# A change to a kernel

A Trainium2 kernel in raw Bass. Each change is traced through the code before it is run; then its result is given, and at the end why.

## The inputs

From the reference program:

~~~python
kernel_name = 'mk_sandwich_d1_jaxref_r4_687e42'
~~~

The reference program's inputs, by name, type and shape:

~~~text
L0_attn_x: float32 [8, 512, 256]
L0_attn_W_in: float32 [1088, 256]
L0_attn_dw_weight: float32 [512, 4]
L0_attn_dw_bias: float32 [512]
L0_attn_W_bc: float32 [4096, 512]
L0_attn_W_out: float32 [256, 512]
L0_attn_skip: float32 [512]
L0_attn_A_log: float32 [32, 32]
L0_attn_dt_bias: float32 [32]
L0_ffn_W1: float32 [1024, 256]
L0_ffn_b1: float32 [1024]
L0_ffn_W2: float32 [256, 1024]
L0_ffn_b2: float32 [256]
~~~

## The kernel

This version passes the check below. Parts that the changes do not touch are left out, as marked.

~~~python
from contextlib import ExitStack
import concourse.bass as bass
from concourse import mybir
F32 = mybir.dt.float32
ALU = mybir.AluOpType
ACT = mybir.ActivationFunctionType
AX = mybir.AxisListType
P = 128
B, T, D = 8, 512, 256
TT = T // P
KD = D // P
DI = 512
KI = DI // P
H, N, DH = 32, 32, 16
HP = P // N
HG = H // HP
NJ = 4
# ... lines 18 to 20 left out
C = 64
NC = T // C
# ... lines 23 to 29 left out
    def __init__(self, ctx, nc, name, per, step=1, credited=True):
        self.sem, self.per, self.step = ctx.enter_context(nc.semaphore(name)), per, step
        self.given = per if credited else 0
    def at(self, b, item):
        return (b * self.per + self.given + item + 1) * self.step
class Own:
    def __init__(self, sem):
        self.sem, self.n = sem, 0
    def one(self):
        self.n += 1
        return 1
# ... lines 41 to 44 left out
def project(nc, a, dram):
    with ExitStack() as ctx:
        def sb(name, shape):
            return ctx.enter_context(nc.sbuf_tensor(name, shape, F32))
        def sem(name):
            return ctx.enter_context(nc.semaphore(name))
        ident = sb("p_ident", [P, P])
        w_in = sb("w_in", [P, KD, 2 * DI + 2 * H])
# ... lines 53 to 71 left out
        ez, ek, lz, w, dt, kd, zero, e_inv, n_alpha, beta = (
            sb(name, [P, P]) for name in ("ez", "ek", "lz", "w", "dt", "kd", "zero", "e_inv", "n_alpha", "beta"))
        gd = sb("gd", [P, P])
# ... lines 75 to 77 left out
        ps_x = [ctx.enter_context(nc.psum_tensor(f"ps_x{k}", [P, T], F32)) for k in range(KD)]
        BANKS = 3
        ps_w = [ctx.enter_context(nc.psum_tensor(f"ps_w{k}", [P, T], F32)) for k in range(BANKS)]
        ps_l = ctx.enter_context(nc.psum_tensor("ps_l", [P, T], F32))
        ps_u = [ctx.enter_context(nc.psum_tensor(f"ps_u{k}", [P, T], F32)) for k in range(2)]
        def sig(name, per, step=1, credited=True):
            return Signal(ctx, nc, "p_" + name, per, step, credited)
# ... lines 85 to 96 left out
        compact_in = sig("compact_in", 2, 16)
# ... lines 98 to 102 left out
        conv_ready = sig("conv_ready", KI)
        val_ready = sig("val_ready", KI)
        svg_ready = sig("svg_ready", KI)
# ... lines 106 to 112 stand in the diff
        u_stored = sig("u_stored", 1, 16)
        own_dve = sem("p_own_dve")
        with nc.Block() as block:
            @block.sync
            def _(sp):
                for dst, src in ((ident, a["ident"]), (taps, a["taps"]), (dw_bias, a["dw_bias"]),
                                 (skip, a["skip"]), (dt_bias, a["dt_bias"])):
                    sp.dma_start(dst.ap(), src).then_inc(consts_in, 16)
                sp.dma_start(w_in.ap(), a["w_inT"].rearrange("(k p) o -> p k o", p=P)).then_inc(consts_in, 16)
                for s in (compact_in, steps_stored, val_stored, gate_stored, svg_stored, u_stored):
                    sp.sem_inc(s.sem, s.given * s.step)
                with sp.Fori(0, B) as b:
                    sp.wait_ge(logit_ready.sem, logit_ready.at(b, 0))
                    for n in range(2):
                        sp.dma_start(compact[:, n, :], logits[n * H:(n + 1) * H, :].rearrange("h (c t) -> h c t", c=TT)
                                     ).then_inc(compact_in.sem, compact_in.step)
                    sp.wait_ge(gate_ready.sem, gate_ready.at(b, KI - 1))
                    sp.dma_start(dram["gateT"][b], gate.ap()).then_inc(gate_stored.sem, gate_stored.step)
# ... lines 131 to 139 stand in the diff
                    sp.wait_ge(svg_ready.sem, svg_ready.at(b, KI - 1))
                    sp.dma_start(dram["svgT"][b], svg.ap()).then_inc(svg_stored.sem, svg_stored.step)
                    sp.wait_ge(u_ready.sem, u_ready.at(b, TT - 1))
                    sp.dma_start(dram["u"][b], u.ap()).then_inc(u_stored.sem, u_stored.step)
                for s in (steps_stored, val_stored, gate_stored, svg_stored, u_stored):
                    sp.wait_ge(s.sem, s.at(B - 1, s.per - 1))
# ... lines 146 to 151 left out
            def _(pe):
# ... lines 153 to 155 left out
                def transpose_xn(b):
                    pe.wait_ge(xn_ready.sem, xn_ready.at(b, TT - 1))
                    pe.wait_ge(xnT_ready.sem, xnT_ready.at(b, -1))
                    for k in range(KD):
                        for t in range(TT):
                            mm = pe.transpose(ps_x[k][:, t * P:(t + 1) * P], xn[:, t, k * P:(k + 1) * P], ident.ap())
                    mm.then_inc(xT_made.sem, xT_made.step)
                def tile(b, i):
# ... lines 164 to 170 left out
                    for k in range(KD):
                        mm = pe.matmul(ps_w[i % BANKS].ap(), w_in[:, k, col:col + P], xnT[:, k, :],
                                       start=(k == 0), stop=(k == KD - 1))
                    mm.then_inc(tile_made.sem, tile_made.step)
                def body(b, last):
                    pe.wait_ge(xnT_ready.sem, xnT_ready.at(b, KD - 1))
                    pe.wait_ge(logit_ready.sem, logit_ready.at(b, -1))
                    for k in range(KD):
                        mm = pe.matmul(ps_l[0:2 * H, :], w_in[:, k, 2 * DI:2 * DI + 2 * H], xnT[:, k, :],
# ... lines 180 to 186 left out
                    for t in range(TT):
                        pe.wait_ge(val_ready.sem, val_ready.at(b, KI - 1))
                        pe.wait_ge(u_ready.sem, u_ready.at(b, t - 2))
                        for k in range(KI):
                            mm = pe.transpose(ps_u[t % 2][:, k * P:(k + 1) * P], val[:, k, t * P:(t + 1) * P], ident.ap())
# ... lines 192 to 244 left out
            def _(dve):
# ... lines 246 to 270 left out
                def convolve(b, taps_):
                    for k in taps_:
                        for i in range(KI):
                            if k == 0:
                                dve.wait_ge(vraw_ready.sem, vraw_ready.at(b, i))
                            src = vraw[:, i, k:k + T]
# ... lines 277 to 279 left out
                            else:
                                ins = dve.scalar_tensor_tensor(out=conv[:, i, :], in0=src, scalar=taps[:, i, k:k + 1],
# ... lines 282 to 344 left out
def mix(nc, a, dram):
    LAST = HG - 1
    HALF = HG // 2
    SEG = NJ * HP * T // P
    STEPS = C // HALF
    with ExitStack() as ctx:
        def sb(name, shape):
            return ctx.enter_context(nc.sbuf_tensor("m_" + name, shape, F32))
        def ps(name):
            return ctx.enter_context(nc.psum_tensor("m_ps_" + name, [P, T], F32))
        def sem(name):
            return ctx.enter_context(nc.semaphore("m_" + name))
        def sig(name, per, step=1, credited=True):
            return Signal(ctx, nc, "m_" + name, per, step, credited)
        ident = sb("ident", [P, P])
        head_sum = sb("head_sum", [P, N])
        causal = sb("causal", [P, C])
        carry = sb("carry", [P, NC, C])
# ... lines 363 to 370 stand in the diff
        valT = sb("valT", [P, KI, T])
        u = sb("u", [P, 2, TT, HP * DH])
        raw = [sb(f"raw{s}", [P, NJ, T]) for s in range(2)]
        sq = sb("sq", [P, 2, T])
        scale = sb("scale", [P, NJ, T])
# ... lines 376 to 387 stand in the diff
        V = sb("V", [P, 2, DH])
        end = sb("end", [P, 2, NC])
        coef = sb("coef", [P, 2, 2, NC])
# ... lines 391 to 393 left out
        ps_g = ctx.enter_context(nc.psum_tensor("m_ps_g", [P, HP, T], F32))
        ps_y = ps("y")
        def ps_dX(c):
            col = PAIRS * C + c // 2 * 2 * DH
            return ps_g[:, 2 + c % 2, col:col + 2 * DH].rearrange("p (r d) -> p r d", r=2)
        consts_in = sem("consts_in")
        const_set = sem("const_set")
        w_in = [sig(f"w_in{j}", HG, 16) for j in range(NJ)]
# ... lines 402 to 412 stand in the diff
        sum_ready = sig("sum_ready", HG)
        det_ready = sig("det_ready", HG)
        a_made = sig("a_made", HG * NJ)
        raw_ready = sig("raw_ready", HG * NJ)
        sq_ready = sig("sq_ready", HG * NJ)
        sums_made = sig("sums_made", HG * NJ)
        norm_ready = sig("norm_ready", HG)
        rows_ready = sig("rows_ready", HG)
        compact_in = sig("compact_in", HG * NJ, 16)
        rows_stored = sig("rows_stored", HG, 16)
        scale_in = sig("scale_in", HG * HP, 16)
        scaled = sig("scaled", HG)
        raw_used = sig("raw_used", HG)
        k_ready = sig("k_ready", HG)
        q_ready = sig("q_ready", HG)
        g_made = sig("g_made", HG)
        g_ready = sig("g_ready", HG * 2)
        kT_made = sig("kT_made", HG * 2)
        kT_ready = sig("kT_ready", HG * 2)
        dX_made = sig("dX_made", HG)
        dX_ready = sig("dX_ready", HG)
        passed, sp_passed = sem("passed"), sem("sp_passed")
        even_outputs = sig("even_outputs", HG)
        coef_ready = sig("coef_ready", HG)
        X_ready = sig("X_ready", HG * (NC - 1))
        y_made = sig("y_made", HG)
        y_ready = sig("y_ready", HG)
        y_stored = sig("y_stored", HG * HP, 16)
        steps_dve, own_dve = sem("steps_dve"), sem("own_dve")
# ... lines 442 to 450 stand in the diff
            @block.sync
            def _(sp):
                for dst, name in ((ident, "ident"), (head_sum, "head_sum"), (A, "a_log")):
                    sp.dma_start(dst.ap(), a[name]).then_inc(consts_in, 16)
# ... lines 455 to 461 stand in the diff
                    return dram[name][b].rearrange("(g h) t -> h g t", h=HP)[h, groups]
                def load_u(b, group):
                    heads_of_group = slice(group * HP * DH, (group + 1) * HP * DH)
                    sp.dma_start(u[:, group % 2], dram["u"][b][:, :, heads_of_group]
# ... lines 466 to 480 stand in the diff
                def load_gd(b, group):
                    d = gd_in[group % 2]
                    for h in range(HP):
                        sp.dma_start(det[group % 2][h * N:(h + 1) * N, :],
                                     spread(dram["gd"][b, group * HP + h])).then_inc(d.sem, d.step)
                def load_factor(b, group):
                    for j, name in enumerate(("beta", "dt", "e_inv")):
                        src = dram[name][b, group * HP:(group + 1) * HP, :].rearrange("h (s t) -> (h s) t", t=SEG)
                        sp.dma_start(factor[j * N:(j + 1) * N, :], src).then_inc(factor_in.sem, factor_in.step)
                def compact_norms(b, group):
                    sp.wait_ge(norm_ready.sem, norm_ready.at(b, group))
                    for j in range(NJ):
                        sp.dma_start(compact[j * N:(j + 1) * N, :],
                                     rows_[j * N:j * N + HP, :].rearrange("h (s t) -> h s t", t=SEG)
                                     ).then_inc(compact_in.sem, compact_in.step)
                def spread_scales(b, group, u_):
                    sp.wait_ge(rows_ready.sem, rows_ready.at(b, group))
                    sp.dma_start(dram["norm"][u_].rearrange("r (s t) -> (r s) t", t=SEG),
# ... lines 499 to 511 stand in the diff
                    load_val(0, kt)
                sp.wait_ge(const_set, 5)
# ... lines 514 to 523 stand in the diff
                load_factor(0, 1)
                def body(b, last):
# ... lines 526 to 535 stand in the diff
                                        sp.wait_ge(val_used[kt].sem, val_used[kt].at(b, 0))
                                    else:
                                        sp.wait_ge(a_made.sem, a_made.at(b, HG * NJ - 1))
                                    load_val(b + 1, kt)
                        if ahead:
                            compact_norms(b, group + 1)
                            spread_scales(b, group + 1, (group + 1) % 2)
                            sp.wait_ge(y_made.sem, y_made.at(b, group - 1))
# ... lines 544 to 553 left out
            def _(pe):
# ... lines 555 to 558 left out
                def product(b, group, j, parts):
                    for kt in parts:
# ... lines 561 to 565 left out
                        mm = pe.matmul(ps_a[j % 2].ap(), w_bc[:, j, kt, :], valT[:, kt, :],
# ... lines 567 to 571 left out
                def sum_squares(b, group, j):
                    pe.wait_ge(sq_ready.sem, sq_ready.at(b, group * NJ + j))
                    pe.wait_ge(norm_ready.sem, norm_ready.at(b, group - 1))
                    pe.matmul(ps_s[j * N:(j + 1) * N, :], head_sum.ap(), sq[:, j % 2, :],
                              start=True, stop=True, skip_group_check=True).then_inc(sums_made.sem, sums_made.step)
                def rows_of(c):
                    return slice(c % 2 * C, (c % 2 + 1) * C)
                def scores(s, c):
                    cols, into = slice(c * C, (c + 1) * C), slice(c // 2 * C, (c // 2 + 1) * C)
# ... lines 581 to 587 stand in the diff
                def chunk_states(s, c):
                    for part in range(2):
                        for h in range(HP):
                            heads = slice(c // 2 * P + h * N, c // 2 * P + (h + 1) * N)
                            mm = pe.matmul(ps_dX(c)[h * N:(h + 1) * N, part, :], kT[rows_of(c), part, heads],
                                           u[rows_of(c), s, c // 2, h * DH:(h + 1) * DH], start=True, stop=True,
                                           skip_group_check=True)
# ... lines 595 to 607 stand in the diff
                    if ahead:
                        product(b, group + 2, 0, (0, 1, 2))
                    pe.wait_ge(kT_ready.sem, kT_ready.at(b, group * 2 + 1))
                    pe.wait_ge(u_in[s].sem, u_in[s].at(b, group // 2))
                    pe.sem_inc(passed, 1)
                    for c in range(NC - 1):
# ... lines 614 to 625 left out
                def inner_outputs(s, odd):
                    for c in range(odd, NC, 2):
                        for h in range(HP):
                            mm = pe.matmul(ps_y[h * N:h * N + DH, c * C:(c + 1) * C],
# ... lines 630 to 633 left out
                def outer_outputs(s, c):
                    cols = slice(c * C, (c + 1) * C)
                    for part in range(2):
                        for h in range(HP):
                            heads = slice(h * N, (h + 1) * N)
# ... lines 639 to 667 left out
                def body(b, last):
                    for group in range(HG):
                        outputs(b, group, not (last and group >= LAST - 1))
                        if not (last and group == LAST):
                            transpose_k(b, group + 1)
                            inner(b, group + 1, not (last and group >= LAST - 2))
# ... lines 674 to 680 stand in the diff
                act.wait_ge(const_set, 5)
                own_a = sem("own_act")
                act.activation(A.ap(), A.ap(), ACT.Exp).then_inc(own_a, 1)
# ... lines 684 to 693 stand in the diff
                        act.wait_ge(raw_used.sem, raw_used.at(b, group - 2))
                    act.wait_ge(a_made.sem, a_made.at(b, group * NJ + j))
                    act.wait_ge(sums_made.sem, sums_made.at(b, group * NJ + j - 2))
                    act.activation(sq[:, j % 2, :], ps_a[j % 2].ap(), ACT.Square).then_inc(sq_ready.sem, sq_ready.step)
                    act.activation(raw[s][:, j, :], ps_a[j % 2].ap(), ACT.Copy).then_inc(raw_ready.sem, raw_ready.step)
                    if loads:
                        act.dma_start(w_bc[:, j, :, :].rearrange("p k m -> p (k m)"),
                                      a["w_bcT"][(group + 1) % HG, j]).then_inc(w_in[j].sem, w_in[j].step)
                def norms(b, group):
                    act.wait_ge(sums_made.sem, sums_made.at(b, group * NJ + NJ - 1))
                    act.wait_ge(compact_in.sem, compact_in.at(b, group * NJ - 1))
                    act.activation(rows_.ap(), ps_s.ap(), ACT.Sqrt).then_inc(norm_ready.sem, norm_ready.step)
                def copy_kT(b, group):
# ... lines 707 to 712 stand in the diff
                    act.wait_ge(X_ready.sem, X_ready.at(b, group * (NC - 1) - 1))
                    for odd in range(2):
                        count = NC // 2 - odd
                        ins = act.activation(dX[:, odd:NC - 1:2].rearrange("p c r d -> p c (r d)"),
                                             ps_g[:, 2 + odd, PAIRS * C:PAIRS * C + count * 2 * DH
                                                  ].rearrange("p (c e) -> p c e", c=count), ACT.Copy)
                    ins.then_inc(dX_ready.sem, dX_ready.step)
# ... lines 720 to 727 left out
                def det_log(b, group):
                    s = group % 2
                    act.wait_ge(gd_in[s].sem, gd_in[s].at(b, (group // 2 + 1) * HP - 1))
                    act.activation(det[s].ap(), det[s].ap(), ACT.Ln, bias=one[:, :],
                                   scale=nA[:, group % HG:group % HG + 1]).then_inc(log_ready.sem, log_ready.step)
                def det_inverse(b, group):
                    act.wait_ge(sum_ready.sem, sum_ready.at(b, group))
# ... lines 735 to 748 stand in the diff
                copy_kT(0, 0)
                copy_dX(0, 0)
                evacuate(0, 2, 0)
                det_log(0, 1)
# ... lines 753 to 758 stand in the diff
                        more = not (last and group >= LAST - 1)
                        here = not (last and group == LAST)
                        ahead = not (last and group >= LAST - 2)
# ... lines 762 to 767 stand in the diff
                        if here:
                            copy_dX(b, unit)
                        if ahead:
# ... lines 771 to 785 stand in the diff
            def _(dve):
                for s in (stepped, sum_ready, rows_ready, scaled, raw_used, k_ready, q_ready, g_ready,
                          coef_ready, X_ready):
                    dve.sem_inc(s.sem, s.given * s.step)
# ... lines 790 to 794 left out
                own = Own(own_dve)
                dve.wait_ge(const_set, 5)
# ... lines 797 to 828 stand in the diff
                    before = steps.n
# ... lines 830 to 840 stand in the diff
                    dve.wait_ge(log_ready.sem, log_ready.at(b, group))
                    dve.tensor_tensor_scan(det[group % 2].ap(), carry.ap().rearrange("p c t -> p (c t)"),
                                           det[group % 2].ap(), 0.0, ALU.mult, ALU.add).then_inc(sum_ready.sem, sum_ready.step)
# ... lines 844 to 868 left out
                def body(b, last):
                    for group in range(HG):
                        s = group % 2
                        r4 = raw[s]
                        psi_b, half, slot = (b, 1, group) if group < HALF else (b + 1, 0, group - HALF)
# ... lines 874 to 876 left out
                        def advance(n):
                            nonlocal done
                            n = min(n, end_at - done)
                            if n and done == 0:
                                start_psi(psi_b, half)
                            step_psi(psi_b, half, done, done + n)
                            done += n
                        dve.wait_ge(scale_in.sem, scale_in.at(b, (group + 1) * HP - 1))
                        dve.wait_ge(raw_ready.sem, raw_ready.at(b, group * NJ + 1))
                        dve.tensor_tensor(r4[:, 0:2, :], r4[:, 0:2, :], scale[:, 0:2, :], ALU.mult).then_inc(own.sem, own.one())
                        b_scaled = own.n
                        advance(1)
# ... lines 889 to 921 stand in the diff
                        dve.wait_ge(raw_used.sem, raw_used.at(b, group))
                        dve.tensor_tensor(q[s][:, 0, :], kt[:, 1, :], q[s][:, 0, :], ALU.subtract).then_inc(own.sem, own.one())
                        advance(1)
                        dve.tensor_tensor(q[s][:, 1, :], q[s][:, 1, :], kt[:, 0, :], ALU.subtract).then_inc(q_ready.sem, q_ready.step)
                        det_end = chunks(det[s].ap())[:, :, C - 1]
                        dve.wait_ge(e_end_in.sem, e_end_in.at(b, HP - 1))
                        dve.tensor_tensor(end.ap(), det_end.unsqueeze(1).to_broadcast([P, 2, NC]), e_end[:, :, group, :],
                                          ALU.mult).then_inc(own.sem, own.one())
# ... lines 930 to 936 stand in the diff
                        if not (last and group == LAST):
                            scales(b, group + 1, advance)
                        dve.wait_ge(y_made.sem, y_made.at(b, group - 1))
                        dve.wait_ge(dX_ready.sem, dX_ready.at(b, group))
                        dve.wait_ge(coef_ready.sem, coef_ready.at(b, group))
                        dve.wait_ge(y_made.sem, y_made.at(b, group - 1))
                        for c in range(NC - 1):
# ... lines 944 to 948 left out
                            into = V.ap() if c else dX[:, 0]
                            dve.tensor_tensor(cross.ap(), coef[:, :, :, c].unsqueeze(3).to_broadcast([P, 2, 2, DH]),
                                              into.unsqueeze(1).to_broadcast([P, 2, 2, DH]), ALU.mult).then_inc(own.sem, own.one())
                            cross_made = own.n
                            advance(1)
                            dve.wait_ge(own.sem, cross_made)
                            flat = cross.ap().rearrange("p o i d -> p (o i) d")
# ... lines 956 to 961 stand in the diff
                            dve.tensor_tensor(g[:, heads, :].rearrange("p h (c t) -> p h c t", c=PAIRS),
                                              ps_g[:, heads, 0:PAIRS * C].rearrange("p h (c t) -> p h c t", c=PAIRS),
# ... lines 964 to 971 stand in the diff
def ffn(nc, a, dram, out):
    F32R = mybir.dt.float32r
    with ExitStack() as ctx:
        def sb(name, shape, dt=F32):
            return ctx.enter_context(nc.sbuf_tensor("f_" + name, shape, dt))
        def sem(name):
            return ctx.enter_context(nc.semaphore("f_" + name))
        def sig(name, per, step=1, credited=True):
            return Signal(ctx, nc, "f_" + name, per, step, credited)
        ident = sb("ident", [P, P])
# ... lines 982 to 993 left out
        half = sb("half", [P, 2])
# ... lines 995 to 1014 left out
        ps_o = [ctx.enter_context(nc.psum_tensor(f"f_ps_o{k}", [P, 2, D], F32)) for k in range(2)]
        ps_x = [ctx.enter_context(nc.psum_tensor(f"f_ps_x{k}", [P, T], F32)) for k in range(KD)]
        ps_h = [ctx.enter_context(nc.psum_tensor(f"f_ps_h{k}", [P, T], F32)) for k in range(2)]
        ps_2 = [ctx.enter_context(nc.psum_tensor(f"f_ps_2{k}", [P, 2, D], F32)) for k in range(2)]
# ... lines 1019 to 1055 left out
        with nc.Block() as block:
# ... lines 1057 to 1206 left out
            def _(dve):
# ... lines 1208 to 1219 left out
                def normalise(dst, src, n, count=None):
                    for t in range(TT):
                        ins = dve.tensor_scalar(dst[:, t, :], src(t), mv[n][:, t, 0:1], rstd[n][:, t:t + 1],
# ... lines 1223 to 1276 left out
                def body(b, s, i, left):
# ... lines 1278 to 1290 left out
                    for half_ in range(2):
                        ins = dve.tensor_tensor(o2[:, 2 * half_:2 * half_ + 2, :], ps_2[half_].ap(),
# ... lines 1293 to 1303 left out
                    dve.tensor_tensor(res.ap(), x1[s].ap(), o2.ap(), ALU.add).then_inc(res_ready.sem, res_ready.step)
                    dve.wait_ge(own.sem, own.n)
                    dve.sem_clear(own.sem)
                    own.n = 0
                rows(dve, body)
def build(nc, a, out):
# ... lines 1310 to 1316 stand in the diff
        "norm": scratch("norm", 2, NJ * HP, T), "yT": scratch("yT", B, HG, HP * DH, T),
    }
    project(nc, a, dram)
    mix(nc, a, dram)
    ffn(nc, a, dram, out)
_OUTS = [((B, T, D), "float32")]
def kernel(L0_attn_x, L0_attn_W_in, L0_attn_dw_weight, L0_attn_dw_bias, L0_attn_W_bc, L0_attn_W_out, L0_attn_skip,
# ... lines 1324 to 1330 left out
    w_in = np.asarray(L0_attn_W_in)
    steps = w_in[2 * DI:].reshape(H, 2, D)
# ... lines 1333 to 1357 left out
~~~

## The check

Each version is built for the chip and then run in the instruction-level simulator with its race detector on. The run must end, and the outputs must be finite and agree with the reference within bounds. A version can fail by a data race, a semaphore race, a deadlock, NaN or inf, wrong values, a read of memory that it has not written, or a refusal by the build. The simulator fills memory that was never written with NaN and refuses most reads of bytes that still belong to an earlier tile.

## Change 1, to the kernel above

~~~diff
--- before.py
+++ after.py
@@ -106,7 +106,7 @@
         steps_ready = sig("steps_ready", 1)
         u_made = sig("u_made", TT)
         u_ready = sig("u_ready", TT)
-        steps_stored = sig("steps_stored", 6, 16)
+        steps_stored = sig("steps_stored", 7, 16)
         val_stored = sig("val_stored", 1, 16)
         gate_stored = sig("gate_stored", 1, 16)
         svg_stored = sig("svg_stored", 1, 16)
@@ -131,9 +131,10 @@
                     sp.wait_ge(val_ready.sem, val_ready.at(b, KI - 1))
                     sp.dma_start(dram["valT"][b], val.ap()).then_inc(val_stored.sem, val_stored.step)
                     sp.wait_ge(steps_ready.sem, steps_ready.at(b, 0))
-                    for name, src in (("n_alpha", n_alpha.ap()), ("beta", beta.ap()), ("dt", dt.ap()),
-                                      ("e_inv", e_inv.ap()), ("gd", gd.ap())):
-                        sp.dma_start(dram[name][b].rearrange("h (c t) -> (h c) t", c=TT), src
+                    for dst, src in ((dram["shear"][b, 1], n_alpha.ap()), (dram["shear"][b, 0], beta.ap()),
+                                     (dram["beta"][b], beta.ap()), (dram["dt"][b], dt.ap()),
+                                     (dram["e_inv"][b], e_inv.ap()), (dram["gd"][b], gd.ap())):
+                        sp.dma_start(dst.rearrange("h (c t) -> (h c) t", c=TT), src
                                      ).then_inc(steps_stored.sem, steps_stored.step)
                     sp.dma_start(dram["e_end"][b].rearrange("h (c o) -> (h c) o", o=2), e_last.ap()
                                  ).then_inc(steps_stored.sem, steps_stored.step)
@@ -363,8 +364,10 @@
         A = sb("A", [P, HG])
         nA = sb("nA", [P, HG])
         one = sb("one", [P, 1])
-        psi = sb("psi", [P, 2, 2, HG, NC, C + 1])
-        shear = sb("shear", [P, 2, HG, T])
+        psi = sb("psi", [P, 2, C + 1, 2, 2, HALF * NC])
+        psi_g = sb("psi_g", [P, 2, 2, NC, C + 1])
+        shear = sb("shear", [P, 2, C, 2, HALF * NC])
+        stage = sb("stage", [P, 2, T])
         prod = sb("prod", [P, 2, 2, HALF * NC])
         e_end = sb("e_end", [P, 2, HG, NC])
         w_bc = sb("w_bc", [P, NJ, KI, P])
@@ -376,12 +379,12 @@
         rows_ = sb("rows", [P, T])
         compact = sb("compact", [P, SEG])
         factor = sb("factor", [P, SEG])
-        k = [sb(f"k{s}", [P, 2, T]) for s in range(2)]
+        k = sb("k", [P, 2, T])
         q = [sb(f"q{s}", [P, 2, T]) for s in range(2)]
         det = [sb(f"det{s}", [P, T]) for s in range(2)]
-        kt = sb("kt", [P, 2, T])
+        kt = scale[:, 0:2, :]
+        kT = scale[:, 2:4, :]
         g = sb("g", [P, HP, PAIRS * C])
-        kT = sb("kT", [P, 2, T])
         dX = sb("dX", [P, NC - 1, 2, DH])
         X = sb("X", [P, NC - 1, 2, DH])
         cross = sb("cross", [P, 2, 2, DH])
@@ -402,11 +405,11 @@
         val_in = [sig(f"val_in{kt}", 1, 16) for kt in range(KI)]
         val_used = [sig(f"val_used{kt}", 1) for kt in range(KI - 1)]
         u_in = [sig(f"u_in{s}", HG // 2, 16) for s in range(2)]
-        n_alpha_in = [sig(f"n_alpha_in{n}", HP, 16) for n in range(2)]
-        beta_in = [sig(f"beta_in{n}", HP, 16) for n in range(HG)]
+        shear_in = sig("shear_in", HG * HP, 16)
         e_end_in = sig("e_end_in", HP, 16)
         factor_in = sig("factor_in", 3 * HG, 16)
-        beta_scaled = sig("beta_scaled", HG)
+        shear_ready = sig("shear_ready", HG)
+        psi_ready = sig("psi_ready", HG)
         stepped = sig("stepped", 2)
         gd_in = [sig(f"gd_in{s}", HG // 2 * HP, 16) for s in range(2)]
         log_ready = sig("log_ready", HG)
@@ -442,9 +445,10 @@
         def chunks(v):
             return v.rearrange("p (c t) -> p c t", c=NC)
         def by_chunk(v):
-            return v.ap().rearrange("p r (c t) -> p r c t", c=NC)
+            return v.rearrange("p r (c t) -> p r c t", c=NC)
         def over_rows_of(v):
             return chunks(v).unsqueeze(1).to_broadcast([P, 2, NC, C])
+        first_stage = [raw[s][:, 2 * n:2 * n + 2, :] for s in range(2) for n in range(2)]
         def spread(src, parts=N):
             return src.unsqueeze(0).to_broadcast([parts, *src.shape])
         with nc.Block() as block:
@@ -455,7 +459,7 @@
                 for odd in range(2):
                     half = slice(odd * C, (odd + 1) * C)
                     sp.dma_start(causal[half, :], a["causal"][half, half]).then_inc(consts_in, 16)
-                for s in (*w_in, *val_in, *u_in, *n_alpha_in, *beta_in, *gd_in, e_end_in, factor_in, compact_in, rows_stored,
+                for s in (*w_in, *val_in, *u_in, *gd_in, shear_in, e_end_in, factor_in, compact_in, rows_stored,
                           scale_in):
                     sp.sem_inc(s.sem, s.given * s.step)
                 def heads(name, b, h, groups):
@@ -466,15 +470,10 @@
                                  ).then_inc(u_in[group % 2].sem, u_in[group % 2].step)
                 def load_val(b, kt):
                     sp.dma_start(valT[:, kt, :], dram["valT"][b][:, kt, :]).then_inc(val_in[kt].sem, val_in[kt].step)
-                def load_n_alpha(b, half):
-                    groups = slice(half * HALF, (half + 1) * HALF)
+                def load_shear(b, group, dst):
                     for h in range(HP):
-                        sp.dma_start(shear[h * N:(h + 1) * N, 1, groups, :],
-                                     spread(heads("n_alpha", b, h, groups))).then_inc(n_alpha_in[half].sem, n_alpha_in[half].step)
-                def load_beta(b, group):
-                    for h in range(HP):
-                        sp.dma_start(shear[h * N:(h + 1) * N, 0, group, :],
-                                                           spread(dram["beta"][b, group * HP + h])).then_inc(beta_in[group].sem, beta_in[group].step)
+                        sp.dma_start(dst[h * N:(h + 1) * N], spread(dram["shear"][b][:, group * HP + h, :])
+                                     ).then_inc(shear_in.sem, shear_in.step)
                 def load_e_end(b):
                     for h in range(HP):
                         sp.dma_start(e_end[h * N:(h + 1) * N, 0, :, :], spread(heads("e_end", b, h, slice(0, HG)))).then_inc(e_end_in.sem, e_end_in.step)
@@ -499,13 +498,14 @@
                                  compact.ap()).then_inc(rows_stored.sem, rows_stored.step)
                     sp.wait_ge(rows_stored.sem, rows_stored.at(b, group))
                     sp.sem_inc(sp_passed, 1)
-                    sp.wait_ge(scaled.sem, scaled.at(b, group - 1))
+                    sp.wait_ge(q_ready.sem, q_ready.at(b, group - 1))
+                    sp.sem_inc(sp_passed, 1)
+                    sp.wait_ge(dX_made.sem, dX_made.at(b, group - 1))
                     for h in range(HP):
                         src = dram["norm"][u_].rearrange("(j h) t -> h j t", h=HP)[h]
                         sp.dma_start(scale[h * N:(h + 1) * N, :, :], spread(src)).then_inc(scale_in.sem, scale_in.step)
-                load_n_alpha(0, 0)
                 for group in range(HALF):
-                    load_beta(0, group)
+                    load_shear(0, group, first_stage[group])
                 for j in range(NJ):
                     sp.dma_start(w_bc[:, j, :, :].rearrange("p k m -> p (k m)"), a["w_bcT"][0, j]).then_inc(w_in[j].sem, w_in[j].step)
                 for kt in range(KI):
@@ -514,10 +514,10 @@
                 load_factor(0, 0)
                 load_gd(0, 0)
                 load_gd(0, 1)
-                load_n_alpha(0, 1)
+                load_e_end(0)
                 for group in range(HALF, HG):
-                    load_beta(0, group)
-                load_e_end(0)
+                    sp.wait_ge(shear_ready.sem, shear_ready.at(0, group - 1 if group > HALF else -1))
+                    load_shear(0, group, stage)
                 load_u(0, 0)
                 compact_norms(0, 0)
                 spread_scales(0, 0, 0)
@@ -526,10 +526,8 @@
                     for group in range(HG):
                         ahead = not (last and group == LAST)
                         if not last:
-                            if group % HALF == 0:
-                                sp.wait_ge(stepped.sem, stepped.at(b, group // HALF))
-                                load_n_alpha(b + 1, group // HALF)
-                            load_beta(b + 1, group)
+                            sp.wait_ge(shear_ready.sem, shear_ready.at(b, HG - 1 if group == 0 else HG + group - 1))
+                            load_shear(b + 1, group, stage)
                             if group == LAST - 1:
                                 for kt in range(KI):
                                     if kt < KI - 1:
@@ -581,7 +579,7 @@
                     for part in range(2):
                         for h in range(HP):
                             heads = slice(h * N, (h + 1) * N)
-                            mm = pe.matmul(ps_g[rows_of(c), h, into], k[s][heads, part, cols], q[s][heads, part, cols],
+                            mm = pe.matmul(ps_g[rows_of(c), h, into], k[heads, part, cols], q[s][heads, part, cols],
                                            start=(part == 0), stop=(part == 1), skip_group_check=True)
                     if c == NC - 1:
                         mm.then_inc(g_made.sem, g_made.step)
@@ -595,13 +593,12 @@
                     if c == NC - 2:
                         mm.then_inc(dX_made.sem, dX_made.step)
                 def transpose_k(b, group):
-                    s = group % 2
                     pe.wait_ge(k_ready.sem, k_ready.at(b, group))
                     pe.wait_ge(g_ready.sem, g_ready.at(b, group * 2 - 1))
                     for part in range(2):
                         for pair in range(PAIRS):
                             mm = pe.transpose(ps_g[:, part, pair * P:(pair + 1) * P],
-                                              k[s][:, part, pair * P:(pair + 1) * P], ident.ap())
+                                              k[:, part, pair * P:(pair + 1) * P], ident.ap())
                         mm.then_inc(kT_made.sem, kT_made.step)
                 def inner(b, group, ahead):
                     s = group % 2
@@ -674,7 +671,7 @@
                 over_rows(pe, body)
             @block.scalar
             def _(act):
-                for s in (beta_scaled, log_ready, det_ready, raw_ready, sq_ready, norm_ready, kT_ready, dX_ready,
+                for s in (shear_ready, psi_ready, log_ready, det_ready, raw_ready, sq_ready, norm_ready, kT_ready, dX_ready,
                           y_ready, y_stored):
                     act.sem_inc(s.sem, s.given * s.step)
                 act.wait_ge(consts_in, 80)
@@ -684,10 +681,21 @@
                 act.wait_ge(own_a, 1)
                 act.activation(nA.ap(), A.ap(), ACT.Copy, scale=-1.0).then_inc(own_a, 1)
                 act.wait_ge(own_a, 2)
-                def scale_beta(b, group):
-                    act.wait_ge(beta_in[group].sem, beta_in[group].at(b, HP - 1))
-                    act.activation(shear[:, 0, group, :], shear[:, 0, group, :], ACT.Copy,
-                                                  scale=A[:, group:group + 1]).then_inc(beta_scaled.sem, beta_scaled.step)
+                def lay_shear(b, group, src, loads=None):
+                    cols = slice(group % HALF * NC, (group % HALF + 1) * NC)
+                    dst = [shear[:, group // HALF, :, comp, cols].rearrange("p t c -> p c t") for comp in range(2)]
+                    act.wait_ge(shear_in.sem, shear_in.at(b, (loads or group + 1) * HP - 1))
+                    act.wait_ge(stepped.sem, stepped.at(b - 1, group // HALF))
+                    act.activation(dst[0], chunks(src[:, 0, :]), ACT.Copy, scale=A[:, group:group + 1])
+                    act.activation(dst[1], chunks(src[:, 1, :]), ACT.Copy).then_inc(shear_ready.sem, shear_ready.step)
+                def gather_psi(b, group):
+                    half, cols = group // HALF % 2, slice(group % HALF * NC, (group % HALF + 1) * NC)
+                    act.wait_ge(stepped.sem, stepped.at(b, group // HALF))
+                    act.wait_ge(raw_used.sem, raw_used.at(b, group - 1))
+                    act.wait_ge(coef_ready.sem, coef_ready.at(b, group - 1))
+                    act.activation(psi_g.ap().rearrange("p r k c t -> p (r k) c t"),
+                                   psi[:, half, :, :, :, cols].rearrange("p t r k c -> p (r k) c t"),
+                                   ACT.Copy).then_inc(psi_ready.sem, psi_ready.step)
                 def evacuate(b, group, j, loads=True):
                     s = group % 2
                     if j == 0:
@@ -707,6 +715,7 @@
                     for part in range(2):
                         act.wait_ge(kT_made.sem, kT_made.at(b, group * 2 + part))
                         act.wait_ge(dX_made.sem, dX_made.at(b, group - 1))
+                        act.wait_ge(scaled.sem, scaled.at(b, group))
                         act.activation(kT[:, part, :], ps_g[:, part, :], ACT.Copy).then_inc(kT_ready.sem, kT_ready.step)
                 def copy_dX(b, group):
                     act.wait_ge(dX_made.sem, dX_made.at(b, group))
@@ -735,14 +744,15 @@
                     act.activation(det[group % 2].ap(), det[group % 2].ap(), ACT.Exp,
                                    scale=-1.0).then_inc(det_ready.sem, det_ready.step)
                 for group in range(HALF):
-                    scale_beta(0, group)
+                    lay_shear(0, group, first_stage[group], HALF)
                 for j in range(NJ):
                     evacuate(0, 0, j)
                 norms(0, 0)
                 for group in range(HALF, HG):
-                    scale_beta(0, group)
+                    lay_shear(0, group, stage)
                 det_log(0, 0)
                 det_inverse(0, 0)
+                gather_psi(0, 0)
                 for j in range(NJ):
                     evacuate(0, 1, j)
                 norms(0, 1)
@@ -753,6 +763,7 @@
                 evacuate(0, 2, 1)
                 evacuate(0, 2, 2)
                 det_inverse(0, 1)
+                gather_psi(0, 1)
                 def body(b, last):
                     for group in range(HG):
                         unit = group + 1
@@ -762,6 +773,8 @@
                         if more:
                             evacuate(b, group + 2, 3, not (last and group == LAST - 2))
                             norms(b, group + 2)
+                        if not last and group == 0:
+                            lay_shear(b + 1, 0, stage)
                         if here:
                             copy_kT(b, unit)
                         store_y(b, group)
@@ -771,15 +784,14 @@
                             evacuate(b, group + 3, 0, not (last and group == LAST - 3))
                         if more:
                             det_log(b, group + 2)
-                        if not last and group == 0:
-                            scale_beta(b + 1, 0)
                         if not last and group < LAST:
-                            scale_beta(b + 1, group + 1)
+                            lay_shear(b + 1, group + 1, stage)
                         if ahead:
                             evacuate(b, group + 3, 1, not (last and group == LAST - 3))
                             evacuate(b, group + 3, 2, not (last and group == LAST - 3))
                         if more:
                             det_inverse(b, group + 2)
+                            gather_psi(b, group + 2)
                 over_rows(act, body)
                 act.wait_ge(y_stored.sem, y_stored.at(B - 1, HG * HP - 1))
             @block.vector
@@ -797,32 +809,27 @@
                 dve.memset(carry[:, :, 0:1], 0.0).then_inc(own.sem, own.one())
                 for row in range(2):
                     for comp in range(2):
-                        dve.memset(psi[:, row, comp, :, :, 0:1], 1.0 if row == comp else 0.0).then_inc(own.sem, own.one())
+                        dve.memset(psi[:, :, 0, row, comp, :], 1.0 if row == comp else 0.0).then_inc(own.sem, own.one())
                 dve.wait_ge(own.sem, own.n)
                 dve.sem_clear(own.sem)
                 own.n = 0
                 steps = Own(steps_dve)
-                psi_t = [psi.ap().rearrange("p r k g c t -> p r k (g c) t")[:, :, :, n * HALF * NC:(n + 1) * HALF * NC, :]
-                         for n in range(2)]
-                shear_t = [shear.ap().rearrange("p k g (c t) -> p k (g c) t", c=NC)[:, :, n * HALF * NC:(n + 1) * HALF * NC, :]
-                           for n in range(2)]
                 def start_psi(b, half):
-                    dve.wait_ge(n_alpha_in[half].sem, n_alpha_in[half].at(b, HP - 1))
-                    dve.wait_ge(beta_scaled.sem, beta_scaled.at(b, half * HALF + HALF - 1))
+                    dve.wait_ge(shear_ready.sem, shear_ready.at(b, half * HALF + HALF - 1))
                     dve.wait_ge(stepped.sem, stepped.at(b, half - 1))
-                    dve.wait_ge(raw_used.sem, raw_used.at(b - 1, half * HALF + HALF - 1))
-                    dve.wait_ge(coef_ready.sem, coef_ready.at(b - 1, half * HALF + HALF - 1))
+                    dve.wait_ge(psi_ready.sem, psi_ready.at(b - 1, half * HALF + HALF - 1))
                 def step_psi(b, half, first, last):
                     for i in range(first, last):
                         t = i // 2
                         if i:
                             dve.wait_ge(steps.sem, steps.n)
                         if i % 2 == 0:
-                            dve.tensor_tensor(prod.ap(), psi_t[half][:, :, :, :, t],
-                                              shear_t[half][:, :, :, t].unsqueeze(1).to_broadcast([P, 2, 2, HALF * NC]),
-                                              ALU.mult).then_inc(steps.sem, steps.one())
+                            dve.tensor_tensor(prod.ap().rearrange("p r k c -> p r (k c)"),
+                                              psi[:, half, t].rearrange("p r k c -> p r (k c)"),
+                                              shear[:, half, t].rearrange("p k c -> p (k c)").unsqueeze(1
+                                              ).to_broadcast([P, 2, 2 * HALF * NC]), ALU.mult).then_inc(steps.sem, steps.one())
                         else:
-                            ins = dve.tensor_tensor(psi_t[half][:, :, :, :, t + 1], psi_t[half][:, :, :, :, t],
+                            ins = dve.tensor_tensor(psi[:, half, t + 1], psi[:, half, t],
                                                     prod[:, :, ::-1, :], ALU.add)
                             ins.then_inc(steps.sem, steps.one()) if t < C - 1 else ins.then_inc(stepped.sem, stepped.step)
                 def step_rows(b, half, t):
@@ -830,11 +837,11 @@
                     for row in range(2):
                         if t:
                             dve.wait_ge(steps.sem, before if row else before - 1)
-                        dve.tensor_tensor(prod[:, row], psi_t[half][:, row, :, :, t], shear_t[half][:, :, :, t],
+                        dve.tensor_tensor(prod[:, row], psi[:, half, t, row], shear[:, half, t],
                                           ALU.mult).then_inc(steps.sem, steps.one())
                     for row in range(2):
                         dve.wait_ge(steps.sem, before + 1 + row)
-                        ins = dve.tensor_tensor(psi_t[half][:, row, :, :, t + 1], psi_t[half][:, row, :, :, t],
+                        ins = dve.tensor_tensor(psi[:, half, t + 1, row], psi[:, half, t, row],
                                                 prod[:, row, ::-1, :], ALU.add)
                         ins.then_inc(steps.sem, steps.one()) if row == 0 or t < C - 1 else ins.then_inc(stepped.sem, stepped.step)
                 def log_sum(b, group):
@@ -889,33 +896,35 @@
                         dve.wait_ge(raw_ready.sem, raw_ready.at(b, group * NJ + 3))
                         dve.tensor_tensor(r4[:, 2:4, :], r4[:, 2:4, :], scale[:, 2:4, :], ALU.mult).then_inc(scaled.sem, scaled.step)
                         advance(1)
-                        dve.wait_ge(own.sem, b_scaled)
-                        dve.wait_ge(kT_made.sem, kT_made.at(b, 2 * (group - 2) + 1))
-                        dve.wait_ge(g_made.sem, g_made.at(b, group - 2))
-                        dve.wait_ge(y_made.sem, y_made.at(b, group - 2))
-                        dve.tensor_tensor(by_chunk(k[s]), over_rows_of(r4[:, 0, :]),
-                                          psi[:, :, 0, group, :, 0:C], ALU.mult).then_inc(own.sem, own.one())
-                        kz_made = own.n
-                        advance(1)
-                        dve.tensor_tensor(by_chunk(kt), over_rows_of(r4[:, 1, :]),
-                                          psi[:, :, 1, group, :, 1:], ALU.mult).then_inc(own.sem, own.one())
-                        kx_made = own.n
-                        advance(1)
                         dve.wait_ge(scaled.sem, scaled.at(b, group))
                         dve.wait_ge(det_ready.sem, det_ready.at(b, group))
                         dve.tensor_tensor(r4[:, 2:4, :], r4[:, 2:4, :],
                                           det[s].ap().unsqueeze(1).to_broadcast([P, 2, T]), ALU.mult).then_inc(own.sem, own.one())
                         c_scaled = own.n
+                        advance(1)
+                        dve.wait_ge(own.sem, b_scaled)
+                        dve.wait_ge(psi_ready.sem, psi_ready.at(b, group))
+                        dve.wait_ge(kT_made.sem, kT_made.at(b, 2 * (group - 1) + 1))
+                        dve.wait_ge(g_made.sem, g_made.at(b, group - 1))
+                        dve.wait_ge(y_made.sem, y_made.at(b, group - 2))
+                        dve.tensor_tensor(by_chunk(k.ap()), over_rows_of(r4[:, 0, :]),
+                                          psi_g[:, :, 0, :, 0:C], ALU.mult).then_inc(own.sem, own.one())
+                        kz_made = own.n
+                        advance(1)
+                        dve.tensor_tensor(by_chunk(kt), over_rows_of(r4[:, 1, :]),
+                                          psi_g[:, :, 1, :, 1:], ALU.mult).then_inc(own.sem, own.one())
+                        kx_made = own.n
+                        advance(1)
                         dve.wait_ge(own.sem, kx_made)
-                        dve.tensor_tensor(k[s].ap(), k[s].ap(), kt.ap(), ALU.add).then_inc(k_ready.sem, k_ready.step)
+                        dve.tensor_tensor(k.ap(), k.ap(), kt, ALU.add).then_inc(k_ready.sem, k_ready.step)
                         advance(1)
                         dve.wait_ge(own.sem, c_scaled)
                         dve.wait_ge(k_ready.sem, k_ready.at(b, group))
                         dve.tensor_tensor(by_chunk(kt), over_rows_of(r4[:, 2, :]),
-                                          psi[:, :, 1, group, :, 1:], ALU.mult).then_inc(own.sem, own.one())
+                                          psi_g[:, :, 1, :, 1:], ALU.mult).then_inc(own.sem, own.one())
                         advance(1)
-                        dve.tensor_tensor(by_chunk(q[s])[:, ::-1], over_rows_of(r4[:, 3, :]),
-                                          psi[:, :, 0, group, :, 1:], ALU.mult).then_inc(raw_used.sem, raw_used.step)
+                        dve.tensor_tensor(by_chunk(q[s].ap())[:, ::-1], over_rows_of(r4[:, 3, :]),
+                                          psi_g[:, :, 0, :, 1:], ALU.mult).then_inc(raw_used.sem, raw_used.step)
                         cz_made = own.n
                         advance(1)
                         dve.wait_ge(own.sem, cz_made)
@@ -930,7 +939,7 @@
                         end_made = own.n
                         advance(1)
                         dve.wait_ge(own.sem, end_made)
-                        dve.tensor_tensor(coef.ap(), psi[:, ::-1, ::-1, group, :, C].rearrange("p r k c -> p k r c"),
+                        dve.tensor_tensor(coef.ap(), psi_g[:, ::-1, ::-1, :, C].rearrange("p r k c -> p k r c"),
                                           end.ap().unsqueeze(2).to_broadcast([P, 2, 2, NC]),
                                           ALU.mult).then_inc(coef_ready.sem, coef_ready.step)
                         advance(1)
@@ -956,6 +965,8 @@
                             dve.tensor_tensor(X[:, c], flat[:, 0:4:3], flat[:, 1:3], ALU.subtract).then_inc(X_ready.sem, X_ready.step)
                             advance(1)
                             dve.wait_ge(X_ready.sem, X_ready.at(b, group * (NC - 1) + c))
+                        if not (last and group == LAST):
+                            log_sum(b, group + 1)
                         for two in range(2):
                             heads = slice(two * 2, two * 2 + 2)
                             dve.wait_ge(g_made.sem, g_made.at(b, group))
@@ -964,8 +975,6 @@
                                               causal.ap().unsqueeze(1).unsqueeze(1).to_broadcast([P, 2, PAIRS, C]),
                                               ALU.mult).then_inc(g_ready.sem, g_ready.step)
                             advance(1)
-                        if not (last and group == LAST):
-                            log_sum(b, group + 1)
                         advance(end_at - done)
                     clear_counts()
                 over_rows(dve, body)
@@ -1310,7 +1319,7 @@
     def scratch(name, *shape):
         return nc.dram_tensor("scratch_" + name, shape, F32, kind="Internal").ap()
     dram = {
-        "n_alpha": scratch("n_alpha", B, H, T), "beta": scratch("beta", B, H, T), "dt": scratch("dt", B, H, T),
+        "shear": scratch("shear", B, 2, H, T), "beta": scratch("beta", B, H, T), "dt": scratch("dt", B, H, T),
         "e_inv": scratch("e_inv", B, H, T), "gd": scratch("gd", B, H, T), "e_end": scratch("e_end", B, H, NC),
         "valT": scratch("valT", B, P, KI, T), "gateT": scratch("gateT", B, P, KI, T),
         "svgT": scratch("svgT", B, P, KI, T), "u": scratch("u", B, P, TT, DI),
~~~

### Trace

1. The hunks, in order.
- `project`: `steps_stored` goes to 7 per row; `n_alpha` and `beta` go to DRAM `shear`.
- Buffers in `mix`: `psi` and `shear` get new layouts; `psi_g` and `stage` are new; `k` becomes single; `kt` and `kT` become halves of `scale`.
- Semaphores: `shear_in`, `shear_ready` and `psi_ready` replace `n_alpha_in`, `beta_in` and `beta_scaled`.
- `by_chunk`, `first_stage`, and the SP credits.
- SP: `load_shear`, two waits in `spread_scales`, the prologue loads, the loads in `body`.
- PE: `k[s]` becomes `k`.
- ACT: `lay_shear`, `gather_psi`, a `scaled` wait in `copy_kT`, new order in prologue and body.
- DVE: psi steps in the new layout, products from `psi_g`, `log_sum` moved ahead of the `g` masks.
- `build`: DRAM `shear` replaces `n_alpha`.

2. `project` store count. The loop issues six DMAs (`shear` 1, `shear` 0, `beta`, `dt`, `e_inv`, `gd`) and `e_end` makes seven, matching `sig("steps_stored", 7, 16)`. The final wait `s.at(B - 1, s.per - 1)` covers all of them. `shear` is [B, 2, H, T], so `dram["shear"][b, 1]` is [H, T], as `n_alpha` was. Component 0 is beta and 1 is n_alpha, the order of the old `shear[:, 0]` and `shear[:, 1]`.

3. Space and shapes. `psi` is 2*65*2*2*32*4 = 66560 bytes per partition, as before; `shear` stays at 32768. `psi_g` adds 8320 and `stage` 4096; one `k`, `kt` and `kT` return 12288. Growth is 128 bytes. In `gather_psi` the source r and k strides are 64 and 32, so (r k) merges with step 32; source and target are [P, 4, 8, 65]. `psi[:, half, t]` merges k and c into 64. These are SBUF fp32 operands with partitions in dim 0.

4. Scale aliasing. DVE reads `scale[:, 0:2]` in the product that sets `b_scaled`, and writes `kt` there only after `dve.wait_ge(own.sem, b_scaled)`. ACT writes `kT` after `scaled.at(b, group)`. The next DMA into `scale` waits for `q_ready.at(b, group - 1)`, carried by the last read of `kt`, and `dX_made.at(b, group - 1)`, carried by the last read of `kT`. The other subtraction reading `kt` is earlier on the same engine, whose queue the Trainium skill's tensor engine page calls strict FIFO. For group 1 both signals belong to group 0, which PE and DVE reach before needing scales of group 1.

5. Single `k`. Group 1's write waits `kT_made.at(b, 1)` and `g_made.at(b, 0)`, covering transposes and scores of group 0. `group - 1` replaces `group - 2` in both, so one slot is protected. `q[s]` keeps two slots and `y_made.at(b, group - 2)`.

6. Does `gather_psi` deadlock? For group 4 ACT reaches it at body group 2, and it waits `stepped.at(b, 1)`, met at the end of DVE group 3. DVE group 3 needs `psi_ready(3)` (ACT group 1), `dX_ready(3)` (`copy_dX` in ACT group 2, earlier), and for group 4 the norms and `det_log`, also earlier in ACT group 2. For group 8, ACT group 6, the same shift applies and `stepped.at(b, 2)` equals the next row's first half. `psi_g` is overwritten only after `raw_used` and `coef_ready` of the previous group, which end its reads. No printed wait forms a cycle.

7. The shear loads in `body`. SP waits `shear_ready.at(b, HG - 1)` at group 0 and `HG + group - 1` otherwise, so the preceding group has been laid before `stage` is refilled. With only four DMAs outstanding on `shear_in`, ACT's target `(group + 1) * HP - 1` needs exactly these. At group 0 of row 0 the target is `shear_ready` 8 + 8 = 16, after group 7 is laid. This closes.

8. The shear loads in the prologue. Initially SP credits `shear_in` with 32 * 16 = 512. Groups 0 to 3 issue sixteen DMAs, bringing it to 768 when all have landed. ACT's first `lay_shear(0, 0, first_stage[0], HALF)` waits `shear_in.at(0, 15)` = (32 + 15 + 1) * 16 = 768.
Can anything else feed this count before they land? SP goes on to `w_bc`, `valT`, `const_set`, `factor`, `gd` and `e_end`, then for group 4 executes `shear_ready.at(0, group - 1 if group > HALF else -1)`. The index is -1, so the target is 0 + 8 - 1 + 1 = 8: exactly ACT's start credit.
That wait passes with no `lay_shear` run. SP then issues four more DMAs on `shear_in` for `stage`.

9. Might something between order these? The SP lines from `load_val(0, kt)` through `sp.wait_ge(const_set, 5)` to the group-4 load are printed, and wait on no shear increment. Who raises `const_set` is left out; however, `shear_in` is a new name and its only printed wait is in `lay_shear`, which ACT reaches after its own `const_set` wait. So `const_set` does not imply that groups 0 to 3 have landed.
The Trainium skill's DMA page says completion is not FIFO per issuing engine, and warns that two in-flight DMAs sharing one semaphore can satisfy a wait meant for the earlier one. Group 4 can add up to 64, so 768 can be met with, for example, group 3's last head short of 16 and group 4 supplying the difference.

10. Consequence. ACT could then read `first_stage[3]`, that is `raw[1][:, 2:4, :]`, while its DMA is landing. The unordered read is a consequence of the ambiguous count: the first defect is the wait at 768. For groups 5 to 7 the SP wait is `shear_ready.at(0, group - 1)`, 8 + 5 for group 5, so those loads are separated. Only the boundary from group 3 to group 4 is open.

11. Remaining places. `first_stage` shares `raw`; `lay_shear` for 0 to 3 precedes `evacuate(0, 0, j)` on ACT. `log_sum(b, group + 1)` moves earlier, still after `log_ready`. The `psi` memset at `t` = 0 covers both halves and `start_psi` waits for `psi_ready` of the earlier row before overwriting. None of these fails in the printed lines.

12. Weighing. Buffers, counts and cross-engine waits otherwise hold. The prologue fault exists on the first row whatever the actual timing, because no wait separates the two load batches on one semaphore. The check's race detector should report a wait that different increments can meet; the data race follows from it. The remaining doubt is whether the detector treats DMAs of one SP queue as completing in order. The forecast is a semaphore race on `shear_in`.

Verdict before the run: it fails with a semaphore race (chance of passing: 27 in 100).

### Result

The version failed with a semaphore race.

~~~text
SemaphoreRace: SP (I-805) increments semaphore 143:m_shear_in from 768 to 784 and is not ordered after Activation (I-6144)'s wait for it >= 768, which can be met by SP (I-764) (incremented it to 528), SP (I-765) (incremented it to 544), SP (I-766) (incremented it to 560), SP (I-767) (incremented it to 576), SP (I-768) (incremented it to 592), SP (I-769) (incremented it to 608), SP (I-770) (incremented it to 624), SP (I-771) (incremented it to 640), SP (I-772) (incremented it to 656), SP (I-773) (incremented it to 672), SP (I-774) (incremented it to 688), SP (I-775) (incremented it to 704), SP (I-776) (incremented it to 720), SP (I-777) (incremented it to 736), SP (I-778) (incremented it to 752), SP (I-779) (incremented it to 768) and also by SP (I-765) (incremented it to 544), SP (I-766) (incremented it to 560), SP (I-767) (incremented it to 576), SP (I-768) (incremented it to 592), SP (
~~~

## Trying a fix

Steps 8 and 9 found this: SP (I-805), 768 to 784, is group 4's first `shear_in` increment, and Activation (I-6144) the first `lay_shear` wait. Group 4 must wait for `shear_ready.at(0, 3)`, 8 + 3 + 1 = 12, as later groups already wait for their predecessor. The message is cut.

~~~diff
--- before.py
+++ after.py
@@ -517,5 +517,5 @@
                 load_e_end(0)
                 for group in range(HALF, HG):
-                    sp.wait_ge(shear_ready.sem, shear_ready.at(0, group - 1 if group > HALF else -1))
+                    sp.wait_ge(shear_ready.sem, shear_ready.at(0, group - 1))
                     load_shear(0, group, stage)
                 load_u(0, 0)
~~~

Reaching 12 requires all four opening `lay_shear` calls, so every wait for 768 has passed before SP adds 16 more. ACT needs only the first sixteen loads, constants and the `stepped` credits for those calls, and SP has issued the loads before it blocks, so no cycle appears. No count or space total changes. The remaining risk is a second fault behind this one, in the reordered `gather_psi` or the aliased `scale`, or in left-out lines; the printed waits cover both places. Chance of passing: 80 in 100.

The patched version failed with a data race.

~~~text
RaceCondition: Single-core race (core 0)
WRITE(m_raw0) without proper synchronization with prior op READ(m_raw0) which is Activation instruction #187, but this WRITE is only synchronized with Activation instructions through #186.
Prior Instruction I-6145 : ACT Activation wait:S[m_stepped]>=1 out=[dt.float32@m_shear_set:[[8192, 128], [1, 8], [64, 64]]] in=[dt.float32@m_raw0_set:[[2048, 128], [1, 512]], 0, dt.float32@m_A_set:[[8, 128], [1, 1]], 0] func=ActivationFunctionType.Copy 
Current Instruction I-6163 : ACT Activation out=[dt.float32@m_raw0_set:[[2048, 128], [1, 512]]] in=[dt.float32@m_ps_a0_set:[[512, 128], [1, 512]], 0, 1, 0] func=ActivationFunctionType.Copy  update:S[m_raw_ready]++1
~~~

### A second try, on top of the first

The run shows the semaphore race gone and a second fault that it hid. The prior read, I-6145, is Activation instruction #187: the beta copy of `lay_shear(0, 0, first_stage[0], HALF)`, the one with scale `A`, after `stepped` >= 1. Its source is `raw[0][:, 0, :]`. The current write, I-6163, is the `Copy` of `evacuate(0, 0, 0)` into the same 512 columns. ACT is synchronised with itself only through #186, since neither `evacuate` nor its printed waits for group 0 observe `shear_ready`; program order, on which step 11 relied, does not satisfy the check. Groups 1 to 3 stage in the other quarters of `raw` and share the slip. A repair must make ACT wait for the fourth copy pair, 8 + 3 + 1 = 12, before any `evacuate`; one wait after the loop covers both `raw` buffers.

~~~diff
--- before.py
+++ after.py
@@ -746,4 +746,5 @@
                 for group in range(HALF):
                     lay_shear(0, group, first_stage[group], HALF)
+                act.wait_ge(shear_ready.sem, shear_ready.at(0, HALF - 1))
                 for j in range(NJ):
                     evacuate(0, 0, j)
~~~

The increment to 12 sits on the last of the eight copies, so the wait covers every read of `first_stage`, and all later writes into `raw` follow it. ACT needs nothing from SP between the last copy and this wait, so no cycle can form; later increments come from ACT itself, after the wait. No count or space changes. The risk is another same-engine overlap of this kind, though `psi_g`, `shear` and `scale` are ordered by printed waits through other engines. Chance of passing: 82 in 100.

The patched version passed the check.

The passing run confirms both waits together (the patched version was not run on a chip). They cure the faults and keep the layout, with some spare order. Try 1's "must wait for" 12 is too strong: 9 already proves that all sixteen loads landed. Try 2's "Groups 1 to 3 ... share the slip" is wrong for group 1 too: `raw[0][:, 2:4, :]` is first written by `evacuate(0, 0, 2)`, whose `a_made` wait follows PE's `raw_ready` wait for `evacuate(0, 0, 0)`. `raw[1]` is written after `gather_psi(0, 0)`, likely ordered through DVE's `start_psi`; 9 would then suffice. The last hunk gives the check the wait it asks for; nothing printed shows that on a chip the later ACT write could overtake the earlier ACT read.

## Why change 1 failed

Two rules decide. The first comes from the first message: an increment is safe if ordered after the wait, or after the increments that the wait counted. Before the change, each group had its own `beta_in` and each half its own `n_alpha_in`, so the batches shared no semaphore.

The second comes from the run of the first try: the check does not take program order on ACT alone as order between a read and a later write of the same bytes. An explicit drain is needed, or a wait that is met, directly or through another engine, only after an increment on that read or on a later compute instruction of its engine. Before the change nothing was staged in `raw`; beta went straight into `shear`, so `evacuate` had no such read in front of it.

On a chip the first fault can do harm: the Trainium skill's DMA page says that two in-flight DMAs on one semaphore can pass a wait before the earlier has landed, with stale reads observed on trn2. ACT could then lay stale shear values (this kernel on a chip: not run).

The trace in hindsight. Step 8 decided the first fault and holds: its target, its guard and the shared semaphore match the message. Step 9's reading of `const_set` rests on left-out lines, but the message confirms that nothing ordered the two batches. The doubt in step 12 is settled: the check does not let the order of one SP queue separate them.

Step 11 let program order on ACT alone keep `evacuate(0, 0, j)` from overwriting `first_stage`, and concluded that nothing else fails in the printed lines. The run after the first try refutes that conclusion with a data race at that place. The order that the step quotes is real, but the check asks for a wait. Step 10 called the data race on `raw[1][:, 2:4, :]` a consequence of the count; the race reported later is a separate one, on `raw[0]`, and the patched version needed a wait on ACT for it.

To carry over. When separate DMA semaphores are merged into one, compute for each later batch the value of the wait that guards it, credits included; a guard equal to the starting credit orders nothing against a consumer still waiting for the earlier batch. When a buffer is borrowed for staging, look also for a wait between the last staging read and the first ordinary write, even on one engine.
